# A change to a kernel

A Trainium2 kernel in Tile. Each change is traced through the code before it is run; then its result is given, and at the end why.

## The inputs

From the reference program:

~~~python
kernel_name = 'mk_gnn_resnorm_d1_gnn_r8_658456'
_drawn_inputs = setup_inputs
def setup_inputs(seed: int=0):
    np.random.seed(seed)
    _w = jnp.asarray
    def _rec_inputs():
        import jax
        import jax.numpy as jnp
        _gk = jax.random.key(seed)
        x = -0.0005121 + 1.001 * jax.random.normal(jax.random.fold_in(_gk, 1), (12500, 64), jnp.float32)
        src = jax.random.randint(jax.random.fold_in(_gk, 2), (400000,), 0, 12500, jnp.int32)
        dst = jnp.minimum((12500 * jax.random.uniform(jax.random.fold_in(_gk, 3), (400000,)) ** 2.0).astype(jnp.int32), 99999)
        _o = jnp.argsort(dst, stable=True)
        src = src[_o]
        dst = dst[_o]
        edge_attr_64 = -9.77346e-05 + 0.999888 * jax.random.normal(jax.random.fold_in(_gk, 12), (400000, 64), jnp.float32)
        return (x, src, dst, edge_attr_64)
    x, src, dst, edge_attr_64 = _rec_inputs()
    def _L0_gnn_setup():
        import jax, jax.numpy as jnp
        import numpy as np
        N_NODES = 6250
        N_EDGES = 100000
        NDIM_IN = 64
        EDIM = 64
        NDIM_OUT = 64
        key = jax.random.key(seed)
        ks = jax.random.split(key, 8)
        def xav(k, shape):
            fan_in, fan_out = (shape[0], shape[-1])
            std = np.sqrt(2.0) * np.sqrt(2.0 / (fan_in + fan_out))
            return jax.random.normal(k, shape, dtype=jnp.float32) * std
        return {'nfeats': jax.random.normal(ks[0], (N_NODES, NDIM_IN), dtype=jnp.float32), 'efeats': jax.random.normal(ks[1], (N_EDGES, EDIM), dtype=jnp.float32), 'W_ne': xav(ks[2], (NDIM_IN + EDIM, NDIM_OUT)), 'W_attn': xav(ks[3], (2 * NDIM_IN + EDIM, 1)), 'b_attn': jnp.zeros((1,), dtype=jnp.float32), 'W_out': xav(ks[4], (NDIM_IN + NDIM_OUT, NDIM_OUT)), 'src': jax.random.randint(ks[5], (N_EDGES,), 0, N_NODES, dtype=jnp.int64 if jax.config.jax_enable_x64 else jnp.int32), 'dst': jax.random.randint(ks[6], (N_EDGES,), 0, N_NODES, dtype=jnp.int64 if jax.config.jax_enable_x64 else jnp.int32)}
    _L0_gnn_all = _L0_gnn_setup()
    _L0_gnn_in = {k: v for k, v in _L0_gnn_all.items() if k in ('W_ne', 'W_attn', 'b_attn', 'W_out')}
    del _L0_gnn_all
    return {'x': x, 'src': src, 'dst': dst, 'edge_attr_64': edge_attr_64, 'L0_gnn_W_ne': _L0_gnn_in['W_ne'], 'L0_gnn_W_attn': _L0_gnn_in['W_attn'], 'L0_gnn_b_attn': _L0_gnn_in['b_attn'], 'L0_gnn_W_out': _L0_gnn_in['W_out']}
def setup_inputs(seed=0):
    import zlib
    import numpy as np
    out = dict(_drawn_inputs(seed))
    spreads = {}
    factors = {}
    for name, (base, spread) in spreads.items():
        noise = np.random.default_rng([zlib.crc32(name.encode()), seed]).standard_normal(out[name].shape)
        drawn = base * np.exp(spread * noise) if base else spread * noise
        out[name] = jnp.asarray(drawn.astype(out[name].dtype))
    for name, factor in factors.items():
        out[name] = (out[name] * factor).astype(out[name].dtype)
    return out
~~~

## The kernel

This version passes the check below. Parts that the changes do not touch are left out, as marked.

~~~python
from contextlib import ExitStack, nullcontext
import concourse.bass as bass
import concourse.tile as tile
from concourse import mybir
from concourse.bass import ds
from concourse.masks import make_identity
from concourse._compat import with_exitstack
F32 = mybir.dt.float32
I32 = mybir.dt.int32
AF = mybir.ActivationFunctionType
OP = mybir.AluOpType
AX = mybir.AxisListType
P = 128
T = 4
GE = P * T
# ... lines 16 to 21 left out
S = 48
BG = 32
SG = 4
BS = 16
HQ = 4
EW = 65
ZB = 8
HB = 5
RING = 3072
NBC = 4
LATE = 8.0
NOW = 2
BF16 = mybir.dt.bfloat16
EngineType = mybir.EngineType
def sorted_path(ctx, tc, x, dst, idx, edge, w_ne, w_attn, b_attn, w_out, out, flag):
    nc = tc.nc
    N, D = x.shape
    E = edge.shape[0]
    NB = (N + P - 1) // P
    NFULL = N // P
    TAIL = N - NFULL * P
    NG = idx.shape[0]
    REST = E - (NG - 1) * GE
    RP = REST // T
    assert REST == P and NG % BG
    within = "a destination is a node"
    const = ctx.enter_context(tc.tile_pool(name="const", bufs=1))
    dram = ctx.enter_context(tc.tile_pool(name="dram", bufs=1, space=bass.MemoryType.DRAM))
    ident = const.tile([P, P], F32, name="ident")
# ... lines 51 to 57 stand in the diff
        sizes.insert(0, min(left, BS))
        left -= sizes[0]
    starts = [sum(sizes[:k]) for k in range(len(sizes))]
    def width(g):
        q = min(1.0, (g + 1) / NG)
        return min(S, int(42 * q + 7) // 4 * 4)
    widths = [width(b0 + G) for b0, G in zip(starts, sizes)]
    eps_col = const.tile([P, 1], F32, name="eps_col")
    nc.vector.memset(eps_col, EPS)
    d3s = [const.tile([P, P + 2], I32, name=f"edges_of{i}") for i in range(2)]
    mrows = [const.tile([1, 2, P + 2], F32, name=f"tops{i}") for i in range(2)]
    srows = [const.tile([1, 2, P + 2], F32, name=f"dens{i}") for i in range(2)]
    for i in range(2):
        nc.vector.memset(d3s[i], N)
# ... lines 72 to 75 left out
    wout = const.tile([D, 2, D], F32, name="wout")
    slots0 = const.tile([P, S], F32, name="slots0")
    nc.gpsimd.iota(slots0, pattern=[[1, S]], base=0, channel_multiplier=0,
                   allow_small_or_imprecise_dtypes=True)
    acc = const.tile([P, RING + S], F32, name="acc")
    xall = const.tile([P, NB, EW], F32, name="xall")
    table = dram.tile([NB * P, EW], F32, name="table")
    SD = (NB * P + 2 * S - 1) // S * S
    sdflat = dram.tile([SD], F32, name="sdflat")
    wins = [dram.tile([P, S], F32, name=f"wins{k}") for k in range((NG + P - 1) // P)]
    d0i = const.tile([1, NG], I32, name="d0i")
    lates = const.tile([P, len(sizes)], F32, name="lates")
    d0b = const.tile([P, NG], F32, name="d0b")
    fars = const.tile([P, len(sizes)], F32, name="fars")
    ups = const.tile([P, len(sizes)], F32, name="ups")
    earlies = const.tile([P, len(sizes)], F32, name="earlies")
    both = const.tile([P, D], F32, name="both")
    scrap_row = const.tile([1, 1], F32, name="scrap_row")
    loop = ExitStack()
    chunks = loop.enter_context(tc.tile_pool(name="chunks", bufs=2))
    feats = loop.enter_context(tc.tile_pool(name="feats", bufs=ZB))
    tiny = loop.enter_context(tc.tile_pool(name="tiny", bufs=2))
    psum = loop.enter_context(tc.tile_pool(name="psum", bufs=2, space=bass.MemoryType.PSUM))
    def cut(bank, *widths):
        at, out_ = 0, []
        for w in widths:
            out_.append(bank[:, at:at + w])
            at += w
        assert at <= 512
        return out_
    fixed = psum.tile([P, 512], F32, name="fixed", bufs=1)
    slots, w_edge, alpha, win, ysum, scrap = cut(fixed, S, D, T * BG, SG * S, SG * T, 8)
    w_edge = w_edge.unsqueeze(1)
    alpha0 = alpha
    alpha = alpha.rearrange("p (t g) -> p t g", t=T)
    win = win.rearrange("p (g s) -> p g s", g=SG)
    ysum = ysum.rearrange("p (g t) -> p g t", g=SG)
    soft = psum.tile([P, 512], F32, name="soft", bufs=1)
    yraw, ev, scan1, scan2 = cut(soft, T * BG, P, P, P)
    yraw = yraw.rearrange("p (t g) -> p t g", t=T)
    lines = psum.tile([P, 512], F32, name="lines", bufs=1)
    ends, ini, farp, w_src = cut(lines, 2 * P, 4, P + 1, D)
    ends = ends[0:1].rearrange("o (k i) -> o k i", k=2)
    pps = psum.tile([P, 512], F32, name="pps", bufs=1)
    pp, pens, w_dst = cut(pps, T * BS, 2 * P, D)
    pp = pp.rearrange("p (t g) -> p t g", t=T)
    pens = pens[0:1].rearrange("o (k i) -> o k i", k=2)
    def listed(k):
        g0, G = starts[k], sizes[k]
        srcs = chunks.tile([P, BS, 2 * T], I32, name="srcs", bufs=3)
        last = g0 + G == NG
        if last:
            nc.vector.memset(srcs, 0)
            nc.sync.dma_start(out=srcs[0:RP, G - 1], in_=idx[NG - 1, P - RP:P])
        for a in range(0, G - last, SG if k == 0 else G):
            b = min(a + (SG if k == 0 else G), G - last)
            nc.sync.dma_start(out=srcs[:, a:b], in_=idx[g0 + a:g0 + b].rearrange("g p c -> p g c"))
        return srcs
    def as_floats(k, srcs):
        G = sizes[k]
        nc.scalar.activation(pp[:, :, 0:G], srcs[:, 0:G, T:2 * T].rearrange("p g t -> p t g"), AF.Copy)
    def slots_of(k):
        g0, G = starts[k], sizes[k]
        drel = chunks.tile([P, T, BG], F32, name="drel", bufs=3)
        nc.vector.tensor_tensor(drel[:, :, 0:G], pp[:, :, 0:G],
                                d0b[:, g0:g0 + G].unsqueeze(1).to_broadcast([P, T, G]), op=OP.subtract)
        if g0 + G == NG:
            nc.vector.memset(drel[RP:2 * RP, :, G - 1:G], -1.0)
            nc.vector.memset(drel[2 * RP:P, :, G - 1:G], -1.0)
        nc.vector.tensor_reduce(fars[:, k:k + 1], drel[:, :, 0:G], axis=AX.XY, op=OP.max)
        nc.vector.tensor_scalar(fars[:, k:k + 1], fars[:, k:k + 1], 1.0 - widths[k], None, op0=OP.add)
        return drel
    def edges(g0, n):
        ze = feats.tile([P, SG, T, D], F32, name="ze", bufs=3)
        whole = min(n, NG - 1 - g0)
        if whole:
            nc.sync.dma_start(out=ze[:, 0:whole].rearrange("p g t f -> p g (t f)"),
                              in_=edge[g0 * GE:(g0 + whole) * GE, :].rearrange("(g p t) f -> p g (t f)", g=whole, t=T))
        if whole < n:
            nc.vector.memset(ze[:, n - 1], 0.0)
            nc.sync.dma_start(out=ze[0:RP, n - 1],
                              in_=edge[E - REST:E, :].rearrange("(p t) f -> p t f", t=T))
        return ze
    def gather(g0, n, srcs, b0, plain):
# ... lines 160 to 168 stand in the diff
    fetched, early = {}, {}
    def ahead_of(g0, n, b0):
        Sk = widths[starts.index(b0)]
        ze = early.pop(g0) if g0 in early else edges(g0, n)
        wrow = tiny.tile([P, SG, S], F32, name="wrow")[:, :, 0:Sk]
        for k in range(g0 // P, (g0 + n - 1) // P + 1):
            a, b1 = max(g0, k * P), min(g0 + n, (k + 1) * P)
            by = nc.sync if b0 else nc.scalar
            by.dma_start(out=wrow[:, a - g0:b1 - g0, :],
                              in_=wins[k][a - k * P:b1 - k * P, 0:Sk].unsqueeze(0).to_broadcast([P, b1 - a, Sk]))
        fetched[g0] = ze, wrow
    def scores(g0, n, zx, drel, b0, plain):
        b = g0 - b0
        Sk = widths[starts.index(b0)]
        ze, wrow = fetched.pop(g0)
        nc.scalar.activation(win[:, 0:n, 0:Sk], wrow[:, 0:n, :], AF.Copy)
        nc.scalar.activation(zx[:, 0:n, :, EW:EW + D], ze[:, 0:n], AF.Copy)
        pr = feats.tile([P, SG, T, D], F32, name="pr", bufs=1)
        nc.vector.tensor_tensor(pr[:, 0:n], ze[:, 0:n],
                                w_edge.unsqueeze(1).to_broadcast([P, n, T, D]), op=OP.mult)
        nc.vector.tensor_reduce(ysum[:, 0:n], pr[:, 0:n], axis=AX.X, op=OP.add)
        if plain:
            nc.vector.tensor_tensor(pr[:, 0:n], zx[:, 0:n, :, 1:EW],
                                    w_src.unsqueeze(1).unsqueeze(1).to_broadcast([P, n, T, D]), op=OP.mult)
            nc.vector.tensor_reduce(zx[:, 0:n, :, 0], pr[:, 0:n], axis=AX.X, op=OP.add)
        nc.vector.tensor_tensor(ysum[:, 0:n], ysum[:, 0:n], zx[:, 0:n, :, 0], op=OP.add)
        hot = work.tile([P, SG, T, S], BF16, name="hot", bufs=HB)[:, :, :, 0:Sk]
        nc.vector.tensor_tensor(
            hot[:, 0:n], slots[:, 0:Sk].unsqueeze(1).unsqueeze(1).to_broadcast([P, n, T, Sk]),
            drel[:, :, b:b + n].rearrange("p t g -> p g t").unsqueeze(3).to_broadcast([P, n, T, Sk]),
            op=OP.is_equal)
        at = pr[:, :, :, 0:Sk]
        nc.vector.tensor_tensor(at[:, 0:n], hot[:, 0:n],
                                win[:, 0:n, 0:Sk].unsqueeze(2).to_broadcast([P, n, T, Sk]), op=OP.mult)
        sdst = tiny.tile([P, SG, T], F32, name="sdst")
        nc.vector.tensor_reduce(sdst[:, 0:n], at[:, 0:n], axis=AX.X, op=OP.add)
        nc.vector.tensor_tensor(yraw[:, :, b:b + n].rearrange("p t g -> p g t"), ysum[:, 0:n], sdst[:, 0:n], op=OP.add)
        return hot
    def in_order(row):
        return row.rearrange("o (g h) -> o h g", h=HQ)
    def to_line(line, col):
        nc.tensor.transpose(in_order(line), col, ident)
    def to_col(col, line):
        nc.tensor.transpose(col, line, ident[0:1, 0:1])
    def turned(table_):
        line = tiny.tile([1, 2, P], F32, name="line")
        nc.scalar.activation(line.rearrange("o k (h g) -> o k h g", h=HQ),
                             table_[:, :, 0:P].rearrange("o k (g h) -> o k h g", h=HQ), AF.Copy)
        for i in range(2):
            to_col(ini[:, i:i + 1], line[:, i, :])
    def neighbours(k):
        g0, G = starts[k], sizes[k]
        d3 = d3s[k % 2]
        last = g0 + G == NG
        if k and G < BS:
            nc.vector.memset(d3, N)
        n = G - 1 if last else G
        for h in range(HQ):
            r0 = 0
            if g0 == 0 and h == 0:
                nc.vector.memset(d3[0:1, 0:1], -1)
                nc.sync.dma_start(out=d3[0:1, 1:P + 2], in_=dst[0:P + 1].unsqueeze(0))
                r0 = 1
            if n > r0:
                at = dst[(g0 + r0) * GE + h * P - 1:(g0 + r0) * GE + h * P]
                nc.sync.dma_start(out=d3[h * BG + r0:h * BG + n, :],
                                  in_=bass.AP(at.tensor, at.offset, [[GE, n - r0], [1, P + 2]]))
        if last:
            nc.sync.dma_start(out=d3[n:n + 1, 0:P + 1], in_=dst[E - P - 1:E].unsqueeze(0))
    def between(k):
        d3 = d3s[k % 2]
        far = rows.tile([P, P + 2], F32, name="far")
        nc.scalar.activation(far, d3, AF.Copy, scale=FAR)
        nc.scalar.activation(farp, d3[:, 0:P + 1], AF.Copy, scale=FAR)
        nfar = tiny.tile([P, 1], F32, name="nfar")
        nc.scalar.activation(nfar, d3[:, P + 1:P + 2], AF.Copy, scale=-FAR)
        step = rows.tile([P, P + 1], F32, name="step", bufs=2)
        nc.vector.tensor_tensor_reduce(step, farp, far[:, 1:P + 2], 1.0, -3e38, OP.subtract, OP.max, ups[:, k:k + 1])
# ... lines 247 to 257 left out
    def lines_of(step, same, pen, mask):
        rw = tiny.tile([1, 4, P], F32, name="rw")
        nc.scalar.activation(rw[:, 0:2, :], pens, AF.Copy)
        nc.scalar.activation(rw[:, 2:4, :], pens, AF.Relu, bias=1.0)
        return step, same, pen, mask, rw
    def softmax(k, about, carry, fill):
        G = sizes[k]
        first = k == 0
        R = HQ * G
# ... lines 267 to 278 left out
        nc.vector.transpose(er.rearrange("r t q -> r (t q)"), yraw.rearrange("p t g -> p (t g)"))
        ev3 = ev.rearrange("r (q t) -> r q t", t=T)
        nc.scalar.activation(ev3, er.rearrange("r t q -> r q t"), AF.Copy)
        nc.vector.scalar_tensor_tensor(ev3, er.rearrange("r t q -> r q t"), SLOPE, ev3, op0=OP.mult, op1=OP.max)
# ... lines 283 to 285 left out
        nc.scalar.activation(bnd, scan2[:, 0:P:P - 1], AF.Copy)
# ... lines 287 to 300 left out
        if not first:
            over = tiny.tile([1, 2], F32, name="over")
            nc.vector.tensor_scalar(over[:, 0:1], rtm[:, 0:1], top[:, 0:1], 0.0, op0=OP.subtract, op1=OP.max)
            nc.scalar.activation(over[:, 1:2], over[:, 0:1], AF.Exp, scale=-1.0)
            nc.scalar.activation(den[:, 0:1], carry[1], AF.Copy, scale=over[:, 1:2])
        nc.vector.tensor_tensor_scan(scan1, same[:, 0:P], ev, 0.0, OP.mult, OP.add)
        nc.vector.tensor_tensor_scan(scan2[:, ::-1], same[:, 1:P + 1][:, ::-1], scan1[:, ::-1], 0.0, OP.mult, OP.max)
        bnd = rows.tile([P, 2], F32, name="bnd")
        nc.scalar.activation(bnd, scan2[:, 0:P:P - 1], AF.Copy)
# ... lines 310 to 312 left out
        nc.vector.tensor_tensor_scan(rts[:, 0:R][:, ::-1], rw[:, 3, 0:R][:, ::-1], ends[:, 1, 0:R][:, ::-1],
                                     0.0, OP.mult, OP.add)
        nc.vector.tensor_tensor_scan(den[:, 1:P + 1], rw[:, 2, :], ends[:, 0, :], den[:, 0:1] if not first else 0.0, OP.mult, OP.add)
        turned(srow)
        fill()
        nc.vector.scalar_tensor_tensor(scan1, mask[:, 1, :], ini[:, 1:2], scan2, op0=OP.mult, op1=OP.add)
        nc.vector.scalar_tensor_tensor(scan2, mask[:, 0, :], ini[:, 0:1], scan1, op0=OP.mult, op1=OP.add)
# ... lines 320 to 322 left out
        nc.vector.tensor_tensor(al.rearrange("r t q -> r q t"), ev.rearrange("r (q t) -> r q t", t=T),
                                share.rearrange("r (q t) -> r q t", t=T), op=OP.mult)
        nc.vector.transpose(alpha0, al.rearrange("r t q -> r (t q)"))
        fac = None
        if not first:
            both_ = scrap[0:1, 0:1]
            nc.vector.tensor_scalar(both_, rts[:, 0:1], den[:, 0:1], None, op0=OP.add)
            part = tiny.tile([1, 1], F32, name="part")
            nc.vector.reciprocal(part, both_)
            keep = tiny.tile([1, 1], F32, name="keep")
            nc.scalar.activation(keep, part, AF.Copy, scale=den[:, 0:1])
            to_col(ini[:, 2:3], keep.to_broadcast([1, P]))
            fac = ini[:, 2:3]
        return fac, (top[:, R:R + 1], den[:, R:R + 1])
    def weights(g0, n, hot, b0):
        b = g0 - b0
        Sk = widths[starts.index(b0)]
        w = work.tile([P, SG, T, S], F32, name="w", bufs=4)[:, :, :, 0:Sk]
        nc.vector.tensor_tensor(
            w[:, 0:n], hot[:, 0:n],
            alpha[:, :, b:b + n].rearrange("p t g -> p g t").unsqueeze(3).to_broadcast([P, n, T, Sk]),
            op=OP.mult)
        return w
    def bank(k):
        return psum.tile([P, SG, P], F32, name="pg", bufs=4)[:, :, 0:widths[k]]
    def products(k, pg, zx, w, groups):
        for g in groups:
            for t in range(T):
                if k + 2 < len(sizes):
                    nc.tensor.matmul(pg[:, g, :], zx[:, g, t, 1:EW + D], w[:, g, t, :],
                                     start=(t == 0), stop=(t == T - 1))
                else:
                    for at in (0, D):
                        nc.tensor.matmul(pg[at:at + D, g, :], zx[:, g, t, 1 + at:1 + at + D], w[:, g, t, :],
                                         start=(t == 0), stop=(t == T - 1))
    def add_in(g0, n, pg, b0, fac):
        Sk = widths[starts.index(b0)]
        _, vs = nc.values_load_multi_w_load_instructions(
            d0i[0:1, g0:g0 + n], engines=(EngineType.DVE,), min_val=0, max_val=RING - 1,
            skip_runtime_bounds_check_because=within)
        for g in range(n):
            if g == 0 and fac is not None:
                a1 = acc[:, ds(vs[0], 1)]
                nc.vector.tensor_scalar(a1, a1, fac, None, op0=OP.mult)
            ag = acc[:, ds(vs[g], Sk)]
            nc.vector.tensor_tensor(ag, ag, pg[:, g, :], op=OP.add)
    CB = 7
    before = ExitStack()
    pre = before.enter_context(tc.tile_pool(name="pre", bufs=2))
    attn = pre.tile([P, 3 * D], F32, name="attn", bufs=1)
    nc.scalar.dma_start(out=attn, in_=w_attn.rearrange("k o -> o k").to_broadcast([P, 3 * D]))
    nc.scalar.dma_start(out=b_col, in_=b_attn.unsqueeze(0).to_broadcast([P, 1]))
    nc.scalar.dma_start(out=wne, in_=w_ne)
    nc.scalar.dma_start(out=wout, in_=w_out.rearrange("(h k) o -> k h o", h=2))
    lists = {0: listed(0)}
    xts = []
    for c0 in range(0, NB, CB):
        c1 = min(c0 + CB, NB)
        f1 = min(c1, NFULL)
        xt = xall[:, c0:c1, :]
        if c1 > NFULL:
            nc.vector.memset(xt[:, NFULL - c0:NB - c0, :], 0.0)
            nc.sync.dma_start(out=xt[0:TAIL, NFULL - c0, 1:EW], in_=x[NFULL * P:N, :])
        if f1 > c0:
            nc.sync.dma_start(
                out=xt[:, 0:f1 - c0, 1:EW],
                in_=x[c0 * P:f1 * P, :].rearrange("(b p) f -> p b f", p=P))
        xts.append(xt)
# ... lines 391 to 395 left out
    wks = [const.tile([P, S], F32, name=f"wk{k}") for k in range(NW)]
    nc.scalar.activation(w_dst, attn[:, D:2 * D], AF.Copy)
    nc.scalar.activation(w_src, attn[:, 0:D], AF.Copy)
    nc.scalar.activation(fixed[:, 0:S], slots0, AF.Copy)
    nc.scalar.activation(fixed[:, S:S + D], attn[:, 2 * D:3 * D], AF.Copy)
    nc.vector.memset(yraw, 0.0)
    with before:
        def window(k):
            nc.gpsimd.indirect_dma_start(
                out=wks[k], out_offset=None, in_=sdflat.rearrange("(r s) -> r s", s=S),
                in_offset=bass.IndirectOffsetOnAxis(ap=d0p[:, k:k + 1], axis=1))
        def dots(c0, c1, by, to):
            prod = pre.tile([P, 2 * CB, D], F32, name="prod")
            n = c1 - c0
            nc.vector.tensor_tensor(prod[:, :n, :], xall[:, c0:c1, 1:EW],
                                    by.unsqueeze(1).to_broadcast([P, n, D]), op=OP.mult)
            nc.vector.tensor_reduce(to, prod[:, :n, :], axis=AX.X, op=OP.add)
# ... lines 413 to 415 left out
        nc.scalar.dma_start(out=sdflat[NB * P:SD].unsqueeze(0), in_=zero)
        nc.sync.dma_start(out=d0p[:, 0:NW - 1], in_=dst[0:(NW - 1) * P * GE].rearrange("(k p e) -> p k e", p=P, e=GE)[:, :, 0])
        nc.sync.dma_start(out=d0p[0:NG - (NW - 1) * P, NW - 1:NW],
                          in_=dst[(NW - 1) * P * GE:E].rearrange("(e o) -> e o", o=1)[0:E - (NW - 1) * P * GE:GE, :])
        with tc.manual_schedule(engines={EngineType.DVE, EngineType.Pool, EngineType.Activation, EngineType.PE, EngineType.SP}):
            lots0 = [(g0, min(SG, sizes[0] - g0)) for g0 in range(0, sizes[0], SG)]
# ... lines 422 to 425 left out
            psd = psum.tile([P, SG, P], F32, name="pg", bufs=4)[0:NB, 0, :]
            nc.tensor.transpose(psd, sd, ident)
# ... lines 428 to 439 left out
            d0f = pre.tile([1, NG], F32, name="d0f", bufs=1)
            nc.vector.tensor_copy(d0f, d0i)
            for g0 in range(0, NG, 3 * P):
                n = min(3 * P, NG - g0)
                pb = psum.tile([P, SG, P], F32, name="pg", bufs=4).rearrange("p k n -> p (k n)")
                nc.tensor.matmul(pb[:, :n], ones_row, d0f[:, g0:g0 + n], start=True, stop=True)
                nc.scalar.activation(d0b[:, g0:g0 + n], pb[:, :n], AF.Copy)
            turns_ = pre.tile([1, NG], F32, name="turns_", bufs=1)
            for r in range(RING, N, RING):
                nc.vector.tensor_scalar(turns_, d0f, float(RING), -float(RING), op0=OP.is_ge, op1=OP.mult)
                nc.vector.tensor_tensor(d0i if r + RING >= N else d0f, turns_, d0f, op=OP.add)
            window(0)
            ahead += [gather(g0, n, lists[0], 0, True) for g0, n in lots0[-1:]]
            for k in range(1, NW):
                window(k)
        last_of_front = nc.vector.memset(scrap_row, 0.0).ins
    work = loop.enter_context(tc.tile_pool(name="work", bufs=2))
    rows = loop.enter_context(tc.tile_pool(name="rows", bufs=1))
    with tc.issue_after(last_of_front):
        nc.vector.memset(acc, 0.0)
    pwt = psum.tile([P, SG, P], F32, name="pg", bufs=4)
    nc.tensor.transpose(pwt[0:D, 0, :], wne, ident)
    wt = work.tile([D, NBC, P], F32, name="xtt", bufs=3)
# ... lines 463 to 468 stand in the diff
            nc.tensor.transpose(pxt[0:D, j, :], xall[:, c0 + j, 1:EW], ident)
        return c0, pxt
    def finish1(c0, pxt):
        n = min(NBC, NB - c0)
# ... lines 473 to 478 stand in the diff
        if a0 == 0 and c0:
            nc.vector.tensor_tensor(acc[:, 0:S], acc[:, 0:S], acc[:, RING:RING + S], op=OP.add)
            nc.vector.memset(acc[:, RING:RING + S], 0.0)
        po = psum.tile([P, NBC, P], F32, name="pg", bufs=4)[:, 0:n, 0:D]
        for j in range(n):
            nc.tensor.matmul(po[:, j, :], xtt[:, j, :], wout[:, 0, :], start=True, stop=False)
            nc.tensor.matmul(po[:, j, :], acc[:, a0 + j * P:a0 + (j + 1) * P], both, start=False, stop=True)
        cleaned.append(c0 + n)
        return c0, po
    def finish3(c0, po, more=True):
        n = min(NBC, NB - c0)
        nf = min(n, NFULL - c0)
        a0 = c0 * P % RING
        if c0 * P + RING < N:
            nc.vector.memset(acc[:, a0:a0 + n * P], 0.0)
        nc.vector.scalar_tensor_tensor(po, po, 0.0, xall[:, c0:c0 + n, 1:EW], op0=OP.max, op1=OP.add)
        mean = tiny.tile([P, NBC], F32, name="mean")[:, 0:n]
        nc.vector.tensor_reduce(mean, po, axis=AX.X, op=OP.add)
        nc.vector.scalar_tensor_tensor(po, mean.unsqueeze(2).to_broadcast([P, n, D]), -1.0 / D, po, op0=OP.mult, op1=OP.add)
        sq = work.tile([P, NBC, D], F32, name="sq", bufs=2)
        nc.scalar.activation(sq[:, 0:n, :], po, AF.Square)
        var = tiny.tile([P, NBC], F32, name="var")[:, 0:n]
        nc.vector.tensor_reduce(var, sq[:, 0:n, :], axis=AX.X, op=OP.add)
        nc.scalar.activation(var, var, AF.Sqrt, scale=1.0 / D, bias=eps_col)
        if more:
            nc.scalar.activation(scrap_row[:, 0:1], ones_row[:, 0:1], AF.Exp)
        nc.vector.reciprocal(var, var)
        yo = work.tile([P, NBC, D], F32, name="yo", bufs=2)
        nc.vector.tensor_tensor(yo[:, 0:n, :], po, var.unsqueeze(2).to_broadcast([P, n, D]), op=OP.mult)
        if nf:
# ... lines 509 to 515 stand in the diff
    for c0 in range(0, NB, NBC):
        share = min(1.0, (c0 + NBC) * P / N) ** 0.5
        need = E * share + LATE * (E * share * (1.0 - share)) ** 0.5 + GE / 4
        while k + 1 < len(sizes) and starts[k + 1] * GE < need:
            k += 1
        due[k].append(c0)
    nc.vector.memset(earlies, 0.0)
    with loop:
        carry = None
        done = []
        lots = [[(g0, min(SG, b0 + G - g0)) for g0 in range(b0, b0 + G, SG)] for b0, G in zip(starts, sizes)]
        for k, parts in enumerate(ENDS, len(sizes) - len(ENDS)):
            lots[k] = [(starts[k] + sum(parts[:i]), n) for i, n in enumerate(parts)]
        flat = [(g0, n, b0) for b0, lot in zip(starts, lots) for g0, n in lot]
        follows = {flat[i][0]: flat[i + 1] for i in range(len(flat) - 1)}
        sums = []
        def add_up(most=SG * BG):
            while sums and most:
                g0, n, pg, b0, fac = sums.pop(0)
                add_in(g0, n, pg, b0, fac)
                most -= 1
# ... lines 537 to 545 stand in the diff
                k, g0, n, zx, w, b0, g, pg = later[0]
                pg = bank(k) if pg is None else pg
                upto = min(n, g + SG // 2)
                products(k, pg, zx, w, range(g, upto))
                later[0][6:] = [upto, pg]
                if upto == n:
                    later.pop(0)
                    behind.append((g0, n, pg, b0, None))
        def meanwhile():
            add_up(1)
            some_products()
        with tc.manual_schedule(engines={EngineType.PE, EngineType.DVE, EngineType.Activation, EngineType.SP}):
            ready = {}
            for k in range(2):
                as_floats(k, lists[k])
                ready[k] = slots_of(k)
            about = between(0)
            at_ends(*about)
            nc.scalar.dma_start(out=wins[0], in_=wks[0])
            ahead_of(*flat[0])
# ... lines 566 to 571 stand in the diff
                    lists[k + 2] = listed(k + 2)
                if k + 1 < len(sizes):
                    neighbours(k + 1)
                tiles = [ahead.pop(0) if ahead else gather(g0, n, srcs, b0, k == 0) for g0, n in lots[k]]
                parts = []
                after = None
                for i, (g0, n) in enumerate(lots[k]):
                    if g0 in follows:
                        ahead_of(*follows[g0])
                    if k == 0 and i == len(lots[k]) - 1:
                        for j in range(1, NW):
                            m = min(P, NG - j * P)
                            nc.sync.dma_start(out=wins[j][0:m, :], in_=wks[j][0:m])
                    hot = scores(g0, n, tiles[i], drel, b0, k == 0)
                    parts.append((g0, n, tiles[i], hot))
                    if i == 0:
# ... lines 588 to 594 stand in the diff
                            after = between(k + 1)
# ... lines 596 to 606 stand in the diff
                    at_ends(*about)
# ... lines 608 to 620 stand in the diff
                    else:
# ... lines 622 to 650 stand in the diff
    E = edge.shape[0]
    NB = (N + P - 1) // P
    NFULL = N // P
    TAIL = N - NFULL * P
    NG = idx.shape[0]
    NSLOT = U + LOOK
    RW = D + 2
    AW = D + RW
    const = ctx.enter_context(tc.tile_pool(name="const", bufs=1))
    dram = ctx.enter_context(tc.tile_pool(name="dram", bufs=1, space=bass.MemoryType.DRAM))
    ident = const.tile([P, P], F32, name="ident")
    make_identity(nc, ident)
    attn = const.tile([P, 3 * D], F32, name="attn")
    nc.sync.dma_start(out=attn, in_=w_attn.rearrange("k o -> o k").to_broadcast([P, 3 * D]))
    b_col = const.tile([P, 1], F32, name="b_col")
    nc.sync.dma_start(out=b_col, in_=b_attn.unsqueeze(0).to_broadcast([P, 1]))
# ... lines 667 to 669 left out
    wout = const.tile([D, 2, D], F32, name="wout")
    nc.scalar.dma_start(out=wout, in_=w_out.rearrange("(h k) o -> k h o", h=2))
    w_edge = attn[:, 2 * D:3 * D].unsqueeze(1)
    part = const.tile([P, 1], F32, name="part")
    nc.gpsimd.iota(part, pattern=[[0, 1]], base=0, channel_multiplier=1,
# ... lines 675 to 679 left out
    nc.vector.tensor_scalar(negslot, part, -FAR, None, op0=OP.mult)
    blk_col = const.tile([P, 1], F32, name="blk_col")
    nc.vector.tensor_scalar(blk_col, part, -float(NB), None, op0=OP.add)
    acc = const.tile([P, NB + 1, AW], F32, name="acc")
    nc.gpsimd.memset(acc, 0.0)
# ... lines 685 to 689 left out
    nc.vector.memset(xt[:, NFULL:NB, :], 0.0)
    nc.vector.memset(xt[:, :, D + 1:D + 2], 1.0)
    CB = 14
    with tc.tile_pool(name="pre", bufs=2) as pre:
        for c0 in range(0, NB, CB):
            c1 = min(c0 + CB, NB)
            f1 = min(c1, NFULL)
# ... lines 697 to 701 left out
            if c1 > NFULL:
                nc.sync.dma_start(out=xt[0:TAIL, NFULL, 0:D], in_=x[NFULL * P:N, :])
            for k, to in ((0, xt[:, c0:c1, D]), (1, st[:, c0:c1, 0])):
                prod = pre.tile([P, CB, D], F32, name="prod")
                nc.vector.tensor_tensor(
                    prod[:, :n, :], xt[:, c0:c1, 0:D],
                    attn[:, k * D:(k + 1) * D].unsqueeze(1).to_broadcast([P, n, D]), op=OP.mult)
                nc.vector.tensor_reduce(to, prod[:, :n, :], axis=AX.X, op=OP.add)
# ... lines 710 to 720 left out
    with tc.tile_pool(name="rng", bufs=1) as rng, \
            tc.tile_pool(name="rngp", bufs=1, space=bass.MemoryType.PSUM) as rngp:
# ... lines 723 to 737 left out
        for op, to in ((OP.min, gmin), (OP.max, gmax)):
# ... lines 739 to 747 left out
        nc.vector.tensor_scalar(lo, part, float(P), None, op0=OP.mult)
# ... lines 749 to 761 left out
        nc.vector.tensor_reduce(last, mark, axis=AX.XY, op=OP.max)
        nc.vector.tensor_scalar(gno, gno, -1.0, float(NG + 1), op0=OP.mult, op1=OP.add)
        nc.vector.tensor_tensor(mark, met, gno, op=OP.mult)
        nc.vector.tensor_reduce(nfirst, mark, axis=AX.XY, op=OP.max)
# ... lines 766 to 789 left out
    work = ctx.enter_context(tc.tile_pool(name="work", bufs=2))
    tiny = ctx.enter_context(tc.tile_pool(name="tiny", bufs=4))
# ... lines 792 to 831 left out
        nc.vector.tensor_reduce(s, prod, axis=AX.X, op=OP.add)
# ... lines 833 to 858 left out
    def weights(psum, pd, low):
        w = work.tile([P, T, P], F32, name="w")
        nc.vector.tensor_tensor(w, pd, low, op=OP.max)
        pw = psum.tile([P, T, P], F32, name="pw")
        for t in range(T):
            nc.tensor.transpose(pw[:, t, :], w[:, t, :], ident)
        wt = work.tile([P, T, P], F32, name="wt")
        nc.scalar.activation(wt, pw, AF.Copy)
        return wt
    def sums(psum, i, b, corr, wt):
        pg = psum.tile([P, AW], F32, name="pg", bufs=1)
# ... lines 870 to 874 left out
        nc.vector.scalar_tensor_tensor(ab, ab, corr, pg, op0=OP.mult, op1=OP.add)
    with tc.tile_pool(name="psum", bufs=2, space=bass.MemoryType.PSUM) as psum:
# ... lines 877 to 904 left out
    with tc.tile_pool(name="fin", bufs=2) as fin, \
            tc.tile_pool(name="finp", bufs=2, space=bass.MemoryType.PSUM) as finp:
        NBC = 4
        for c0 in range(0, NB, NBC):
# ... lines 909 to 923 left out
            xtt = fin.tile([D, NBC, P], F32, name="xtt")
# ... lines 925 to 929 left out
            po = finp.tile([P, NBC, D], F32, name="po")
# ... lines 931 to 972 left out
):
    nc = tc.nc
    mark = ctx.enter_context(tc.tile_pool(name="mark", bufs=1))
    flag = mark.tile([1, 1], I32, name="flag")
# ... lines 977 to 983 left out
def _groups(src, dst):
# ... lines 985 to 989 left out
    parts = [np.concatenate([rows(src), rows(dst)], axis=2)]
# ... lines 991 to 994 left out
    return np.ascontiguousarray(np.concatenate(parts, axis=0))
def kernel(x, src, dst, edge_attr_64, L0_gnn_W_ne, L0_gnn_W_attn, L0_gnn_b_attn, L0_gnn_W_out):
# ... lines 997 to 1012 left out
    for name, a in arrays.items():
        a = np.ascontiguousarray(a)
        maps[f"in_{name}_dram"] = a
        args.append(nc.dram_tensor(f"in_{name}_dram", a.shape, mybir.dt.from_np(a.dtype),
                                   kind="ExternalInput").ap())
    args.append(nc.dram_tensor("out_0_dram", arrays["x"].shape, F32, kind="ExternalOutput").ap())
# ... lines 1019 to 1022 left out
~~~

## The check

Each version is built for the chip and then run in the instruction-level simulator with its race detector on. The run must end, and the outputs must be finite and agree with the reference within bounds. A version can fail by a data race, a semaphore race, a deadlock, NaN or inf, wrong values, a read of memory that it has not written, or a refusal by the build. The simulator fills memory that was never written with NaN and refuses most reads of bytes that still belong to an earlier tile. Tile gives a tile its slot at its first write; tiles of one tag take their slots in the order in which the code first writes them, while other ready work may be reordered; a deadlock over slots is found when the kernel is built.

## Change 1, to the kernel above

~~~diff
--- before.py
+++ after.py
@@ -51,7 +51,9 @@
     make_identity(nc, ident)
     ones_row = const.tile([1, P], F32, name="ones_row")
     nc.vector.memset(ones_row, 1.0)
-    ENDS = ((3, 3, 3, 3), (3, 3, 2, 2), (3, 2, 2, 1))
+    ones_col = const.tile([P, 1], F32, name="ones_col")
+    nc.vector.memset(ones_col, 1.0)
+    ENDS = ((3, 3, 3, 3), (3, 3, 3, 3), (2, 2, 1, 1))
     sizes = [sum(parts) for parts in ENDS]
     left = NG - sum(sizes)
     while left > 0:
@@ -160,9 +162,10 @@
         zx = feats.tile([P, SG, T, EW + D], F32, name="zx")
         for g in range(n):
             for t in range(T):
-                at = srcs[:, g0 + g - b0, t:t + 1]
+                r = RP if g0 + g == NG - 1 else P
+                at = srcs[0:r, g0 + g - b0, t:t + 1]
                 nc.gpsimd.indirect_dma_start(
-                    out=zx[:, g, t, 1:EW] if plain else zx[:, g, t, 0:EW], out_offset=None,
+                    out=zx[0:r, g, t, 1:EW] if plain else zx[0:r, g, t, 0:EW], out_offset=None,
                     in_=x[:, :] if plain else table[:, :],
                     in_offset=bass.IndirectOffsetOnAxis(ap=at, axis=0))
         return zx
@@ -463,6 +466,22 @@
     nc.vector.tensor_copy(wt[:, 0, :], pwt[0:D, 0, :])
     nc.tensor.matmul(pwt[:, 1, 0:D], wt[:, 0, :], wout[:, 1, :], start=True, stop=True)
     nc.vector.tensor_copy(both, pwt[:, 1, 0:D])
+    def late_of(k):
+        nc.vector.tensor_scalar(lates[:, k:k + 1], d0b[:, starts[k] + sizes[k] - 1:starts[k] + sizes[k]],
+                                float(S - RING - cleaned[-1] * P), None, op0=OP.add)
+    def raised():
+        worst = tiny.tile([P, 4], F32, name="worst")
+        bad = tiny.tile([P, 4], F32, name="bad")
+        for i, (col, op) in enumerate(((fars, OP.max), (ups, OP.max), (lates, OP.max), (earlies, OP.min))):
+            nc.vector.tensor_reduce(worst[:, i:i + 1], col, axis=AX.X, op=op)
+        nc.vector.tensor_scalar(bad[:, 0:3], worst[:, 0:3], 0.0, None, op0=OP.is_gt)
+        nc.vector.tensor_scalar(bad[:, 3:4], worst[:, 3:4], 0.0, None, op0=OP.is_lt)
+        pbad = psum.tile([P, SG, P], F32, name="pg", bufs=4)[0:1, 0, 0:4]
+        nc.tensor.matmul(pbad, ones_col, bad, start=True, stop=True)
+        some = tiny.tile([1, 1], F32, name="some")
+        nc.vector.tensor_reduce(some, pbad, axis=AX.X, op=OP.max)
+        nc.vector.tensor_scalar(some, some, 1.0, None, op0=OP.min)
+        nc.vector.tensor_copy(flag, some)
     def finish0(c0):
         pxt = psum.tile([P, NBC, P], F32, name="pg", bufs=4)
         for j in range(min(NBC, NB - c0)):
@@ -473,6 +492,16 @@
         xtt = work.tile([D, NBC, P], F32, name="xtt", bufs=3)
         nc.scalar.activation(xtt[:, 0:n, :], pxt[0:D, 0:n, :], AF.Copy)
         return c0, xtt
+    def front(c0, xtt, po):
+        for j in range(min(NBC, NB - c0)):
+            nc.tensor.matmul(po[:, j, :], xtt[:, j, :], wout[:, 0, :], start=True, stop=True)
+        return c0, po
+    def behind_front(c0, po):
+        a0 = c0 * P % RING
+        for j in range(min(NBC, NB - c0)):
+            nc.tensor.matmul(po[:, j, :], acc[:, a0 + j * P:a0 + (j + 1) * P], both, start=False, stop=True,
+                             skip_group_check=True)
+        return c0, po
     def finish2(c0, xtt):
         n = min(NBC, NB - c0)
         a0 = c0 * P % RING
@@ -509,7 +538,7 @@
             nc.sync.dma_start(out=out[c0 * P:(c0 + nf) * P, :].rearrange("(b p) f -> p b f", p=P),
                               in_=yo[:, 0:nf, :])
         if n > nf:
-            nc.sync.dma_start(out=out[NFULL * P:N, :], in_=yo[0:TAIL, n - 1, :])
+            nc.scalar.dma_start(out=out[NFULL * P:N, :], in_=yo[0:TAIL, n - 1, :])
     cleaned = [0]
     due = [[] for _ in sizes]
     k = 0
@@ -537,9 +566,6 @@
                 k = starts.index(b0)
                 if g0 + n == b0 + sizes[k]:
                     done.extend(due[k])
-                    if due[k] and k + 1 < len(sizes):
-                        nc.vector.tensor_scalar(earlies[:, k:k + 1], d0b[:, starts[k + 1]:starts[k + 1] + 1],
-                                                -float((due[k][-1] + NBC) * P), None, op0=OP.add)
         later, behind = [], []
         def some_products():
             if later:
@@ -566,6 +592,7 @@
             turned_x, ready_x, open_ = finish0(0), None, None
             for k, G in enumerate(sizes):
                 b0 = starts[k]
+                final = k + 1 == len(sizes)
                 srcs, drel = lists.pop(k), ready.pop(k)
                 more = k + 2 < len(sizes)
                 if more:
@@ -588,7 +615,10 @@
                         about = lines_of(*about)
                         if turned_x:
                             ready_x, turned_x = finish1(*turned_x), None
-                    if i == 1:
+                        if due[k] and not final:
+                            nc.vector.tensor_scalar(earlies[:, k:k + 1], d0b[:, starts[k + 1]:starts[k + 1] + 1],
+                                                    -float((due[k][-1] + NBC) * P), None, op0=OP.add)
+                    if i == (0 if final else 1):
                         if more:
                             as_floats(k + 2, lists[k + 2])
                         if k + 1 < len(sizes):
@@ -596,11 +626,28 @@
                         if open_:
                             finish3(*open_)
                             open_ = None
+                    if final and i == 1:
+                        late_of(k)
+                        raised()
+                        fronts = [front(*ready_x, pps[:, T * BS:T * BS + NBC * D].rearrange("p (j d) -> p j d", d=D))]
+                        c0 = ready_x[0] + NBC
+                        assert NB - NBC // 2 <= c0 < NB
+                        x1 = finish1(*finish0(c0))
+                        fronts.append(front(*x1, pps[:, T * BS + 2 * P + D:512].rearrange("p (j d) -> p j d", d=D)))
                 fac, carry = softmax(k, about, carry, meanwhile)
                 while later:
                     some_products()
+                if final:
+                    nc.scalar.activation(scrap_row[:, 0:1], ones_row[:, 0:1], AF.Sqrt)
+                    lasts = [(g0, n, zx, weights(g0, n, hot, b0)) for g0, n, zx, hot in parts]
                 sums.extend(behind)
                 behind.clear()
+                if final:
+                    for i, (g0, n, zx, w) in enumerate(lasts):
+                        pg = bank(k)
+                        products(k, pg, zx, w, range(n))
+                        sums.append((g0, n, pg, b0, fac if i == 0 else None))
+                    break
                 add_up()
                 if after:
                     about = after
@@ -608,13 +655,12 @@
                 if done and ready_x:
                     assert done.pop(0) == ready_x[0]
                     open_, ready_x = finish2(*ready_x), None
-                if not ready_x and k + 1 < len(sizes) and cleaned[-1] < NB:
+                if not ready_x and cleaned[-1] < NB:
                     turned_x = finish0(cleaned[-1])
-                nc.vector.tensor_scalar(lates[:, k:k + 1], d0b[:, b0 + G - 1:b0 + G],
-                                        float(S - RING - cleaned[-1] * P), None, op0=OP.add)
+                late_of(k)
                 for i, (g0, n, zx, hot) in enumerate(parts):
                     w = weights(g0, n, hot, b0)
-                    if i < NOW or k + 1 == len(sizes):
+                    if i < NOW:
                         pg = bank(k)
                         products(k, pg, zx, w, range(n))
                         sums.append((g0, n, pg, b0, fac if i == 0 else None))
@@ -622,29 +668,12 @@
                         later.append([k, g0, n, zx, w, b0, 0, None])
                 if more:
                     ready[k + 2] = slots_of(k + 2)
-            if open_:
-                finish3(*open_)
             add_up()
-        bad = tiny.tile([P, 4], F32, name="bad")
-        worst = tiny.tile([P, 4], F32, name="worst")
-        nc.vector.tensor_reduce(worst[:, 0:1], fars, axis=AX.X, op=OP.max)
-        nc.vector.tensor_reduce(worst[:, 3:4], lates, axis=AX.X, op=OP.max)
-        nc.vector.tensor_reduce(worst[:, 1:2], ups, axis=AX.X, op=OP.max)
-        nc.vector.tensor_reduce(worst[:, 2:3], earlies, axis=AX.X, op=OP.min)
-        nc.vector.tensor_scalar(bad[:, 0:1], worst[:, 0:1], 0.0, None, op0=OP.is_gt)
-        nc.vector.tensor_scalar(bad[:, 3:4], worst[:, 3:4], 0.0, None, op0=OP.is_gt)
-        nc.vector.tensor_scalar(bad[:, 1:2], worst[:, 1:2], 0.0, None, op0=OP.is_gt)
-        nc.vector.tensor_scalar(bad[:, 2:3], worst[:, 2:3], 0.0, None, op0=OP.is_lt)
-        pbad = psum.tile([P, SG, P], F32, name="pg", bufs=4)[0:1, 0:4]
-        for k in range(4):
-            nc.tensor.matmul(pbad[:, k, :], bad[:, k:k + 1], ident, start=True, stop=True)
-        some = tiny.tile([1, 1], F32, name="some")
-        nc.vector.tensor_reduce(some, pbad, axis=AX.XY, op=OP.max)
-        nc.vector.tensor_copy(flag, some)
-        for c0 in done:
-            if not ready_x or ready_x[0] != c0:
-                ready_x = finish1(*finish0(c0))
-            finish3(*finish2(*ready_x), more=False)
+            assert done == [c0 for c0, _ in fronts] and open_ is None
+            for part in fronts:
+                behind_front(*part)
+        for part in fronts:
+            finish3(*part, more=False)
 def general_path(ctx, tc, x, dst, idx, edge, w_ne, w_attn, b_attn, w_out, out):
     nc = tc.nc
     N, D = x.shape
~~~

### Trace

1. The hunks in order.
- `ones_col` [128,1] is added and memset; `ENDS` becomes sums 12, 12, 6.
- `gather`: for group NG-1 only partitions `0:RP` of `zx` are gathered.
- New `late_of` and `raised` (tags `worst`, `bad`, `some`, one `pg` tile, matmul with `ones_col`).
- New `front` and `behind_front`, the two matmuls of `finish2` split apart.
- The tail output DMA moves to the scalar queue.
- The `earlies` write moves from `add_up` into the `i == 0` step.
- The final chunk runs `finish3(*open_)` at i = 0, then `late_of`, `raised` and two `front` calls into `pps` at i = 1.
- After the final softmax: a dummy Sqrt, all `weights`, all `products`, `break`.
- The ending becomes an assert, `behind_front`, then `finish3` on both parts.

2. Constants. N = 12500, NB = 98, NFULL = 97, TAIL = 84. GE = 512, NG = 782, REST = 400000 − 781·512 = 128, RP = 32. `left` = 782 − 30 = 752 = 47·16, so there are 47 chunks of 16, then 12, 12, 6, fifty chunks in all. The last chunk starts at group 776; its lots are (776,2), (778,2), (780,1), (781,1). The second last starts at 764, edge 391168.

3. The gather. For g0 = 781, n = 1, `r = RP`, so `zx[0:32, 0, t, 0:EW]` is written for t = 0..3. The tile is `[P, SG, T, EW + D]`, freshly allocated under tag `zx` with ZB = 8 slots. The other writer is in `scores`: `nc.scalar.activation(zx[:, 0:n, :, EW:EW + D], ze[:, 0:n], AF.Copy)`, which covers columns 65..128 on all partitions. `plain` is false here (k = 49), so the reduce into column 0 does not run. Before the change, `memset(srcs, 0)` gave partitions 32..127 index 0, and the gather filled them with table row 0. Now columns 0..64 of partitions 32..127 have no writer under this tile.

4. Who reads them? In `scores`: `nc.vector.tensor_tensor(ysum[:, 0:n], ysum[:, 0:n], zx[:, 0:n, :, 0], op=OP.add)` reads column 0 on all 128 partitions. In `products`, with k + 2 ≥ 50, `zx[:, g, t, 1 + at:1 + at + D]` at `at = 0` reads columns 1..64 on all 128 partitions as the stationary operand. Does masking save the read? `drel` is −1 on those partitions, so `hot` and `w` are zero there and a finite stale value would contribute nothing to the sums. The mask acts on the result, and the read still takes place. The slot has been used before: about 200 `zx` tiles rotate through 8 slots, so the bytes belong to an earlier `zx` tile, which the simulator refuses to read. This happens at i = 3 of the final chunk on every schedule.

5. Slots of `zx` and `w`. Chunks 47 to 49 have four lots each, so 8 slots hold two chunks as before. `lasts` holds four `w` tiles with bufs = 4. The `later` products of chunk 48 are emptied by `while later` before that line, so the earlier `w` tiles have only TensorE readers already issued.

6. Slots of `pg` (bufs = 4). On entering chunk 49, `sums` holds two banks from chunk 48 (i < NOW). At i = 1 `raised` takes `pbad` (read at once by the reduce) and `finish0` takes `pxt` (read at once by `finish1`). The `open_` tile is finished at i = 0, and `turned_x` is consumed at i = 0. In softmax, `meanwhile` calls `add_up(1)` before `some_products`; some `fill()` calls stand in left-out lines, so the count is not formed. After softmax, up to two `behind` banks and any left in `sums` are unread while four new banks are asked for. Their release needs `add_up()` on VectorE after the loop; the `weights` come earlier on VectorE and need no `pg` slot, and `add_in` runs in list order, oldest first. Each freed slot lets TensorE write the next bank, so the printed lines form no cycle.

7. The asserts. For c0 = 92, share = min(1, 12288/12500)^0.5 = 0.99148, E·share = 396593, √(396593·0.00852) = 58.1, need = 396593 + 465 + 128 = 397186. Chunk 49 starts at 776·512 = 397312, which is not below need, so k stops at 48: block 92 is due in chunk 48. For c0 = 96, need = 400128, due in 49. For c0 = 88, share = √(11776/12500) = 0.97061, need ≈ 388243 + 855 + 128 = 389226; starts[48]·512 = 391168 is above it and starts[47]·512 = 385024 below, so it is due in 47. Chunk 47's last lot is summed after softmax 48, so `finish2(88)` runs there, `cleaned[-1]` = 92, and `ready_x[0]` = 92 in the final chunk. Then c0 = 96 meets 96 ≤ 96 < 98, and `done` ends as [92, 96], equal to `fronts`. This holds provided earlier blocks, one per chunk, have not fallen behind: each block of 512 nodes near the end spans about 8200 edges, about one chunk of 8192, so a lag is possible but not shown.

8. `pps` columns. `pp` is 0:64, `pens` 64:320, `w_dst` 320:384. Front one is 64:320, on top of `pens`, last read by `lines_of` at i = 0. Front two is 384:512, two blocks of 64, matching n = 2.

9. Written-bits in `pps`. `front` issues six matmuls with `start=True` into one bank, each over all four quadrants. The Trainium skill, page "PSUM — Partial Sum Buffer", states that such a matmul clears the bits of the whole bank on the quadrants it writes, and that a later matmul without the flag overwrites where the bit is clear. After six, only columns 448:512 keep their bits. `behind_front` with `start=False` then overwrites the x·W part for node blocks 92 to 96. If the run reached it, the values of about 640 rows would be wrong. How `skip_group_check` is treated the Trainium skill does not say.

10. `raised`. `fars[:, 49]` is written by `slots_of(49)` in chunk 47, `ups[:, 49]` by `between(49)` in chunk 48, `lates[:, 49]` by `late_of` just before, and `earlies` is memset first. The matmul contracts 128 partitions of `ones_col` and `bad` into [1,4], SBUF inputs and a PSUM output. All columns have writers.

11. Remaining hunks. The ring fold in `finish2` applies at a0 = 0; 92·128 mod 3072 = 2560 and 96·128 mod 3072 = 0, so block 96 loses the fold of `acc[:, RING:RING + S]` into `acc[:, 0:S]`, a further source of wrong values. The scalar queue is a legal HWDGE issuer for the tail store, and Tile orders it after the write of `yo`.

12. Ranking. The build should succeed if the asserts of step 7 hold and no slot cycle exists. In the run, the read of `zx[32:128, 0, :, 0]` in `scores` for group 781 comes first and is certain; the overwritten partial sums of step 9 and the lost fold would show only at the final comparison. The forecast is a refused read of bytes that belong to an earlier tile.

Verdict before the run: it reads memory that it has not written, or goes out of bounds (chance of passing: 3 in 100).

### Result

The version read memory that it had not written, or went out of bounds.

~~~text
RuntimeError: Attempt to read data for sbuf tensor zx_24088 (id: 2589) accessed memory that's potentially conflicting with
  - zx_23242 (line 162, id: 2484)
~~~

## Trying a fix

Steps 3 and 4 found it: the refused zx_24088 read concerns partitions 32 to 127, where only zx_23242's bytes remain; line 162 is that earlier tile's. Zeros there keep the short gather. Steps 9 and 11 name two faults behind it in `front` and `behind_front`, mended too.

~~~diff
--- before.py
+++ after.py
@@ -161,4 +161,7 @@
     def gather(g0, n, srcs, b0, plain):
         zx = feats.tile([P, SG, T, EW + D], F32, name="zx")
+        if g0 + n == NG:
+            nc.vector.memset(zx[RP:2 * RP, n - 1, :, 0:EW], 0.0)
+            nc.vector.memset(zx[2 * RP:P, n - 1, :, 0:EW], 0.0)
         for g in range(n):
             for t in range(T):
@@ -495,8 +498,11 @@
     def front(c0, xtt, po):
         for j in range(min(NBC, NB - c0)):
-            nc.tensor.matmul(po[:, j, :], xtt[:, j, :], wout[:, 0, :], start=True, stop=True)
+            nc.tensor.matmul(po[:, j, :], xtt[:, j, :], wout[:, 0, :], start=(j == 0 and c0 + NBC < NB), stop=True,
+                             skip_group_check=True)
         return c0, po
     def behind_front(c0, po):
         a0 = c0 * P % RING
+        if a0 == 0:
+            nc.vector.tensor_tensor(acc[:, 0:S], acc[:, 0:S], acc[:, RING:RING + S], op=OP.add)
         for j in range(min(NBC, NB - c0)):
             nc.tensor.matmul(po[:, j, :], acc[:, a0 + j * P:a0 + (j + 1) * P], both, start=False, stop=True,
~~~

Zeros now cover every unwritten gather byte, and their wait is for TensorE products issued before chunk 49. One start, on block 92, clears the `pps` bank; the other five front matmuls overwrite clear bits and the second products add. Block 96 receives the wrapped columns. Remaining risks are the treatment of unstarted groups, left-out lines that touch `pps`, and a slot cycle through the new VectorE wait. The three repairs together make a pass more likely than not. Chance of passing: 76 in 100.

The patched version passed the check.

The run confirms that the patched version passes the check; it was not run on a chip. The two memsets cure the fault for the check and keep the short gather, at the price of two VectorE writes before the last gather. Limiting the readers of `zx` to `0:RP` would be another place. "only zx_23242's bytes remain" is too wide: `scores` writes columns 65 to 128.

## Why change 1 failed

The rule is the check's own: most reads of bytes that still belong to an earlier tile are refused, this one in `scores` among them, whatever the value does later. Before the change the full gather protected these lines: `memset(srcs, 0)` gave the spare partitions index 0, so all 128 were written.

The old bytes are finite gathered rows, and `drel` = −1 makes `hot` and so `w` zero there, so the products of those partitions add nothing. Column 0 also enters `yraw`, and some of the lines of `softmax` that use it are left out.

On a chip. Only the checker objects to this read; by the code and the pages no harm to the result on a chip follows from it (not run). The faults of steps 9 and 11 are separate.

The trace in hindsight. Steps 3 and 4 decided it, and they hold. The lost fold of step 11 holds by the code: after the fold at block 72, the columns `acc[:, RING:RING + S]` are filled only by groups whose window crosses 12288, and with a `width` of 48 these start at 12241..12287. Recounts of steps 2, 7 and 8 agree. The build succeeded, which settles the lag doubt of step 7 and the slot cycle of step 6; step 6 rested on left-out `fill()` calls. No run shows the faults of steps 9 and 11 by themselves: the failing version stopped before them, and the patched version mends them together with the read, so their effect on the values was not measured.

To carry over. When a gather or DMA into a rotating tile is narrowed to fewer partitions, check every later reader of that tile for the same slice, or write the rest of the tile; a zero mask on the result does not remove the read.
